# A change to a kernel

A Trainium2 kernel in Tile for eight cores. Each change is traced through the code before it is run; then its result is given, and at the end why.

## The inputs

From the reference program:

~~~python
kernel_name = 'mk_adj_resnorm_d4_adj_r2_aa7710'
~~~

The reference program's inputs, by name, type and shape, before any split over the cores:

~~~text
x: bfloat16 [64, 128, 128]
adj: bfloat16 [64, 128, 128]
L0_gnn_W: bfloat16 [128, 128]
L0_gnn_a: bfloat16 [256]
L1_gnn_W: bfloat16 [128, 128]
L1_gnn_a: bfloat16 [256]
L2_gnn_W_l: bfloat16 [128, 128]
L2_gnn_W_r: bfloat16 [128, 128]
L2_gnn_w_attn: bfloat16 [16]
L3_gnn_widths: bfloat16 [20]
L3_gnn_offsets: bfloat16 [20]
L3_gnn_w_in2f: bfloat16 [128, 128]
L3_gnn_fw1: bfloat16 [20, 128]
L3_gnn_fb1: bfloat16 [128]
L3_gnn_fw2: bfloat16 [128, 128]
L3_gnn_fb2: bfloat16 [128]
L3_gnn_ow1: bfloat16 [128, 128]
L3_gnn_ob1: bfloat16 [128]
L3_gnn_ow2: bfloat16 [128, 128]
L3_gnn_ob2: bfloat16 [128]
~~~

## The kernel

This version passes the check below. Parts that the changes do not touch are left out, as marked.

~~~python
import math
import numpy as np
from concourse import mybir
BF = mybir.dt.bfloat16
F32 = mybir.dt.float32
I32 = mybir.dt.int32
OP = mybir.AluOpType
AF = mybir.ActivationFunctionType
AX = mybir.AxisListType
G8 = ("core_a", "core_b", "hbm")
def input_shard_spec():
    return {"x": (G8, None, None), "adj": (G8, None, None)}
NS = 6
SWITCH = 4.0
BACKLOG = 3.0
XLAT, SLAT = 0.2, 0.08
TABLE = {AF.Exp: "E", AF.Tanh: "E", AF.Derivative_Erf: "G", AF.Softplus: "P", AF.Sin: "N"}
def is_ap(v):
    return hasattr(v, "ap") and hasattr(v, "tensor")
def region(a):
    dims = [tuple(d) for d in a.ap]
    ps, pn = dims[0]
    w = mybir.dt.size(a.dtype) if hasattr(mybir.dt, "size") else (4 if a.dtype in (F32, I32) else 2)
    p0, o = a.offset // ps, a.offset % ps
    n = sum((c - 1) * s for s, c in dims[1:]) + 1
    return (a.tensor.name, p0, p0 + pn, o * w, (o + n) * w)
def numel(a):
    n = 1
    for _, c in list(a.ap)[1:]:
        n *= c
    return n
class Op:
    def __init__(self, engs, calls, reads, writes, table=None, dma=0.0, name=""):
        self.engs, self.calls, self.reads, self.writes = engs, calls, reads, writes
        self.table, self.dma, self.name = table, dma, name
        self.preds, self.succs = set(), []
class Recorder:
    def __init__(self, nc):
        self.nc = nc
        self.real = {"V": nc.vector, "S": nc.scalar, "P": nc.gpsimd, "T": nc.tensor, "Y": nc.sync}
        self.ops = []
        self.group = None
    def eng(self, key):
        return Eng(self, key)
    def cost(self, e, fn, out, ins, args, kw):
        n = numel(out)
        if fn == "memset":
            return 0.1
        if e == "T":
# ... lines 50 to 63 left out
        elif fn in ("tensor_scalar", "tensor_copy"):
            rate = 0.26 if (sb and bf) else 0.52 if (sb or bf) else 1.042
        return nin * rate / 1000 + 0.066 + aps
    def call(self, key, fn, args, kw):
        aps = [a for a in args if is_ap(a)] + [v for k, v in kw.items() if is_ap(v) and k != "out"]
        if "out" in kw:
# ... lines 70 to 75 left out
            op = Op({key: 0.51 if key == "P" else 0.4}, [], reads, [region(out)], dma=dur, name=out.tensor.name)
        else:
# ... lines 78 to 83 left out
            engs = {e: self.cost(e, fn, out, ins, args, kw) for e in keys}
            op = Op(engs, [], reads, writes, name=fn + " " + out.tensor.name)
            op.table = next((TABLE[a] for a in args if isinstance(a, type(AF.Exp)) and a in TABLE), None) if key == "S" else None
        op.calls.append((fn, args, kw))
        self.add(op)
    def add(self, op):
        g = self.group
        if g is None:
            self.ops.append(op)
        elif not g:
            g.append(op)
            self.ops.append(op)
        else:
            h = g[0]
            for e in h.engs:
                h.engs[e] += op.engs[e]
            h.calls += op.calls
            h.reads += op.reads
            h.writes += op.writes
    def grp(self):
        import contextlib
        @contextlib.contextmanager
        def cm():
            self.group = []
            yield
            self.group = None
        return cm()
    def special(self, eng, dur, reads, writes, fn, name):
        self.ops.append(Op({eng: dur}, [fn], [region(a) for a in reads], [region(a) for a in writes], name=name))
    def build(self):
        hist = {}
        for i, op in enumerate(self.ops):
# ... lines 116 to 126 left out
            for t, p0, p1, b0, b1 in ws:
                h = hist.setdefault(t, [])
                h[:] = [x for x in h if not (p0 <= x[2][0] and x[2][1] <= p1 and b0 <= x[2][2] and x[2][3] <= b1)]
                h.append((i, True, (p0, p1, b0, b1)))
            for t, p0, p1, b0, b1 in rs:
                hist.setdefault(t, []).append((i, False, (p0, p1, b0, b1)))
            for j in op.preds:
                self.ops[j].succs.append(i)
        for op in reversed(self.ops):
            d = min(op.engs.values()) + (op.dma + 1.6 if op.dma else 0)
            op.rank = d + max([self.ops[k].rank + XLAT for k in op.succs], default=0.0)
    def schedule(self, switch=SWITCH, backlog=BACKLOG):
        ops = self.ops
        n = len(ops)
        left = [len(o.preds) for o in ops]
        ready = [0.0] * n
        fin = [0.0] * n
        on = [None] * n
        free = {"V": 0.0, "S": 0.0, "P": 0.0, "T": 0.0, "Y": 0.0}
        cand = {e: set() for e in free}
        table = None
        dmafree = 0.0
        order = []
        def rdy(i, e):
            return max([0.0] + [fin[j] + (SLAT if on[j] == e and not ops[j].dma else XLAT) for j in ops[i].preds])
        for i in range(n):
            if not left[i]:
                for e in ops[i].engs:
                    cand[e].add(i)
        rcache = {}
        while len(order) < n:
            best = None
            for e, cs in cand.items():
                if not cs:
                    continue
                st = {}
                for i in cs:
                    k = (i, e)
                    if k not in rcache:
                        rcache[k] = rdy(i, e)
                    st[i] = max(free[e], rcache[k])
                if e == "P":
                    own = [i for i in cs if "V" not in ops[i].engs]
                    flex = [i for i in cs if "V" in ops[i].engs]
                    now = min([st[i] for i in cs])
                    load = max(0.0, free["V"] - now) + sum(
                        ops[i].engs["V"] for i in cand["V"] if rcache.get((i, "V"), 0.0) <= now + 0.5
                    )
                    pool = list(own)
                    if load >= backlog:
                        pool += flex
                    if not pool:
                        continue
                    m = min(st[i] for i in pool)
                    near = [i for i in pool if st[i] <= m + 0.05]
                    no = [i for i in near if i in own]
                    pick = max(no, key=lambda i: ops[i].rank) if no else min(near, key=lambda i: (ops[i].rank, i))
                else:
                    m = min(st.values())
                    near = [i for i in cs if st[i] <= m + 0.05]
                    pick = max(
                        near,
                        key=lambda i: (
                            ops[i].rank - (switch if e == "S" and ops[i].table not in (None, table) else 0.0),
                            -i,
                        ),
                    )
                key = (st[pick], e)
                if best is None or key < best[0]:
                    best = (key, pick, e)
            if best is None:
                backlog = -1.0
                continue
            (t, _), i, e = best
            op = ops[i]
            if e == "S" and op.table not in (None, table):
                t += 1.28
                table = op.table
# ... lines 205 to 209 left out
            if op.dma:
                d0 = max(t + 1.03, dmafree)
                dmafree = d0 + op.dma
                fin[i] = dmafree + 0.95 - XLAT
            for q in ops[i].engs:
                cand[q].discard(i)
            order.append((t, len(order), i, e))
            for k in op.succs:
                left[k] -= 1
                if not left[k]:
                    for q in ops[k].engs:
                        cand[q].add(k)
        self.span = max(fin)
        self.busy = {e: sum(ops[i].engs[e] for _, _, i, x in order if x == e) for e in free}
        self.order = order
        return order
    def emit(self):
        for _, _, i, e in self.order:
            for c in self.ops[i].calls:
                if callable(c):
                    c()
                    continue
                fn, args, kw = c
                if e == "S" and fn == "tensor_copy":
                    fn = "copy"
                getattr(self.real[e], fn)(*args, **kw)
class Eng:
    def __init__(self, rec, key):
        self.__dict__.update(rec=rec, key=key)
    def __getattr__(self, fn):
        return lambda *args, **kw: self.rec.call(self.key, fn, args, kw)
def kernel(tc, ins, outs):
    nc = tc.nc
    x_d, adj_d, out_d = ins["x"], ins["adj"], outs[0]
    R = Recorder(nc)
    V, S, P, T, Y_, VP, VS = (R.eng(k) for k in ("V", "S", "P", "T", "Y", "VP", "VS"))
    import contextlib
    es = contextlib.ExitStack()
    with es:
        cp = es.enter_context(tc.sbuf_pool(name="const", bufs=1))
        wp = es.enter_context(tc.sbuf_pool(name="work", bufs=1))
        pp = es.enter_context(tc.psum_pool(name="ps", bufs=1))
        def ct(name, shape, dt):
            return cp.tile(shape, dt, name=name, tag=name)
        rings = {}
        def ring(pool, tag, shape, dt, bufs):
            if tag not in rings:
                rings[tag] = [[pool.tile(list(shape), dt, name=f"{tag}_{k}", tag=f"{tag}_{k}") for k in range(bufs)], 0]
            r = rings[tag]
            r[1] += 1
            return r[0][(r[1] - 1) % len(r[0])]
        def wt(tag, shape, dt, bufs=1):
            return ring(wp, tag, shape, dt, bufs)
        def pm(shape=(128, 512), dt=F32):
            t = ring(pp, "m", (128, 512), F32, 2)[:]
            if dt == BF:
                t = t.bitcast(BF)
            n = 1
            for v in shape[1:]:
                n *= v
            t = t[:, :n]
            if len(shape) == 3:
                t = t.rearrange("p (a b) -> p a b", a=shape[1])
            elif len(shape) == 4:
                t = t.rearrange("p (a b c) -> p a b c", a=shape[1], b=shape[2])
            return t
        def pa(shape, tag):
            return ring(pp, tag, shape, F32, 1)
        def ph():
            return ring(pp, "h", (128, 1024), F32, 2)
        def mm(out, lhsT, rhs, start=True, stop=True):
            T.matmul(out, lhsT, rhs, start=start, stop=stop)
        def const_table(name, arr):
            d = nc.inline_tensor(arr.astype(np.float32), name=name + "_c")
            t = ct(name, list(arr.shape), BF)
            P.dma_start(out=t[:], in_=d[:, :])
            return t
        def load(eng, name, shape, src):
            t = ct(name, shape, BF)
            eng.dma_start(out=t[:], in_=src)
            return t
        def row(src, p):
            n = 1
            for v in src.shape:
                n *= v
            if len(src.shape) == 2:
                src = src.rearrange("g f -> (g f)")
            return src.rearrange("(o e) -> o e", o=1).broadcast_to([p, n])
        pi = np.arange(128)[:, None]
        x0 = ct("x0", [128, 8, 128], BF)
        A = ct("A", [128, 8, 128], BF)
        ident = const_table("ident", np.eye(128))
# ... lines 302 to 316 left out
        Y_.dma_start(out=wo[:, 0, 0:20], in_=row(ins["L3_gnn_widths"][:], 128))
        Y_.dma_start(out=wo[:, 1, 0:20], in_=row(ins["L3_gnn_offsets"][:], 128))
        fw1x = ct("fw1x", [21, 128], BF)
        Y_.dma_start(out=fw1x[0:20, :], in_=ins["L3_gnn_fw1"][:, :])
        Y_.dma_start(out=fw1x[20:21, :], in_=row(ins["L3_gnn_fb1"][:], 1))
        fts = {}
        fpair = {}
        def gauss_load(b):
            if b % 2 == 0:
                fpair[b // 2] = wt("f", [128, 2, 4096], BF, bufs=2)
            fts[b] = fpair[b // 2][:, b % 2]
            for q in range(4):
                P.dma_start(
                    out=fts[b][32 * q : 32 * q + 32, :], in_=row(adj_d[b, 32 * q : 32 * q + 32, :], 32)
                )
        gauss_load(0)
        W1 = load(Y_, "W1", [128, 128], ins["L1_gnn_W"][:, :])
        a1 = load(Y_, "a1", [128, 2], ins["L1_gnn_a"][:].rearrange("(t f) -> f t", t=2))
        gauss_load(1)
        Wl = load(Y_, "Wl", [128, 128], ins["L2_gnn_W_l"][:, :])
        Wr = load(Y_, "Wr", [128, 128], ins["L2_gnn_W_r"][:, :])
        wB = load(Y_, "wB", [128, 16], row(ins["L2_gnn_w_attn"][:], 128))
        gauss_load(2)
        gauss_load(3)
        win = load(Y_, "win", [128, 128], ins["L3_gnn_w_in2f"][:, :])
        fw2 = load(Y_, "fw2", [128, 128], ins["L3_gnn_fw2"][:, :])
        fb2B = load(Y_, "fb2B", [128, 128], row(ins["L3_gnn_fb2"][:], 128))
        ow1 = load(Y_, "ow1", [128, 128], ins["L3_gnn_ow1"][:, :])
        ow2 = load(Y_, "ow2", [128, 128], ins["L3_gnn_ow2"][:, :])
        ob1 = load(Y_, "ob1", [128, 1], ins["L3_gnn_ob1"][:].rearrange("(f o) -> f o", o=1))
        ob2B = load(Y_, "ob2B", [128, 128], row(ins["L3_gnn_ob2"][:], 128))
        fw2B = ct("fw2B", [128, 128, 128], BF)
        ones = ct("ones", [128, 128], BF)
        V.memset(ones[:], 1.0)
        halfpi = ct("halfpi", [128, 1], F32)
        V.memset(halfpi[:], math.pi / 2)
        mhalf = ct("mhalf", [128, 8], F32)
        V.memset(mhalf[:], -0.5)
        def transp(src, name):
            ps = pm((128, 128), BF)
            T.transpose(ps[:], src, ident[:])
            t = ct(name, [128, 128], BF)
            V.tensor_copy(t[:], ps[:])
            return t
        def wrep(WT, a, t, name):
            ps = pm((128, 128))
            mm(ps[:], WT[:], a[:, t : t + 1].broadcast_to([128, 128]))
            r = ct(name, [128, 128], BF)
            V.tensor_copy(r[:], ps[:])
            return r
# ... lines 367 to 375 left out
        K = {}
        def consts_l3():
# ... lines 378 to 393 left out
            for q in range(4):
                V.tensor_scalar(
                    fw1p[:, :, q, :], ps[:].rearrange("p (c g) -> p c g", c=4), qf[:, q : q + 1], None, OP.mult
                )
            K.update(gs=gs, gb=gb, fw1p=fw1p)
        def consts_l1():
            W1T = transp(W1[:], "W1T")
            K["w1i"] = wrep(W1T, a1, 0, "w1i")
            K["w1j"] = wrep(W1T, a1, 1, "w1j")
# ... lines 403 to 421 left out
        AT = ct("AT", [128, 8, 128], BF)
        rcT = ct("rcT", [128, 8, 128], BF)
# ... lines 424 to 427 left out
        x2 = x2_
        x3 = x0
        def transpose_g(src, g0, n, tag):
            ps = pm((128, n * 128), BF)
            for k in range(n):
                T.transpose(ps[:, k * 128 : k * 128 + 128], src[:, g0 + k, :], ident[:])
            t = (st_ if n == 4 else wt)(tag, [128, n, 128], BF, bufs=2)
            VS.tensor_copy(t[:], ps[:].rearrange("p (g q) -> p g q", g=n))
            return t
        def rsqrt_dve(v, n):
# ... lines 438 to 446 left out
            return y
        def layer_norm(s, n, out, newton=False):
            st = wt("st", [128, 4, 6], F32, bufs=2)
            for k in range(n):
                V.bn_stats(st[:, k, :], s[:, k, :])
            sm = wt("sm", [128, 4, 2], F32, bufs=2)
            V.tensor_tensor(sm[:, :n], st[:, :n, 1:3], st[:, :n, 4:6], OP.add)
            dm = wt("dm", [128, 4], F32, bufs=2)
            V.tensor_tensor(dm[:, :n], st[:, :n, 1], st[:, :n, 4], OP.subtract)
            V.tensor_tensor(dm[:, :n], dm[:, :n], dm[:, :n], OP.mult)
            V.scalar_tensor_tensor(dm[:, :n], sm[:, :n, 1], 1.0 / 32, dm[:, :n], OP.mult, OP.add)
            V.tensor_scalar(dm[:, :n], dm[:, :n], 0.25, 1e-5, OP.mult, OP.add)
            mean = wt("mean", [128, 4], F32, bufs=2)
            V.tensor_scalar(mean[:, :n], sm[:, :n, 0], 0.5, None, OP.mult)
            if newton:
                rs = rsqrt_dve(dm, n)
            else:
                rs = wt("rs", [128, 4], F32, bufs=2)
                P.tensor_tensor(rs[:, :n], dm[:, :n], mhalf[:, :n], OP.pow)
            for k in range(n):
                V.tensor_scalar(
                    out[:, k, :], s[:, k, :], mean[:, k : k + 1], rs[:, k : k + 1], OP.subtract, OP.mult
                )
        def prep(h):
            g0 = 4 * h
            sl = slice(g0, g0 + 4)
            ps = pm((128, 512), BF)
            for k in range(4):
                T.transpose(ps[:, k * 128 : k * 128 + 128], A[:, g0 + k, :], ident[:])
            V.tensor_copy(AT[:, sl, :], ps[:].rearrange("p (g q) -> p g q", g=4))
            V.tensor_scalar(m15[:, sl], A[:, sl], 0.0, -1e15, OP.is_le, OP.mult)
            V.tensor_scalar(m30[:, sl], A[:, sl], 0.0, -1e30, OP.is_equal, OP.mult)
            V.scalar_tensor_tensor(A2[:, sl], A[:, sl], 0.0, A[:, sl], OP.is_equal, OP.add)
        def prep_rc():
            rt = st_("rt", [128, 8, 128], F32, bufs=1)
            V.scalar_tensor_tensor(rt[:], AT[:], -1.0, AT[:], OP.mult, OP.max)
            V.tensor_scalar(rt[:], rt[:], 5.0, None, OP.min)
            S.activation(rt[:], rt[:], AF.Sin, bias=halfpi[:], scale=-math.pi / 5)
            V.tensor_scalar(rcT[:], rt[:], 0.5, 0.5, OP.mult, OP.add)
        def gauss_act(b):
            f = fts[b]
            S.activation(f, f, AF.Derivative_Erf, bias=K["gb"][:], scale=K["gs"][:])
        def gauss_pair(p):
            f = fpair[p][:].rearrange("p a b -> p (a b)")
            S.activation(f, f, AF.Derivative_Erf, bias=K["gb"][:], scale=K["gs"][:])
        fwf = fw2B[:].rearrange("p g f -> p (g f)")
        scrs = [fwf[:, 2048 * k : 2048 * k + 2048] for k in range(8)]
        scrs += [wt("N", [128, 16, 128], BF, bufs=5)[:].rearrange("p a b -> p (a b)") for _ in range(3)]
        soff = {}
        top = [0]
        def st_(tag, shape, dt, bufs=1):
            n = 1
            for v in shape[1:]:
                n *= v
            w = n * (2 if dt == F32 else 1)
            w = (w + 15) // 16 * 16
            if tag not in soff:
                slots = []
                for _ in range(bufs):
                    if top[0] % 2048 + w > 2048:
                        top[0] = (top[0] // 2048 + 1) * 2048
                    slots.append(top[0])
                    top[0] += w
                assert top[0] <= 2048 * len(scrs), (tag, top[0])
                soff[tag] = [slots, 0]
            slots, cnt = soff[tag]
            soff[tag][1] += 1
            o = slots[cnt % bufs]
            ap = scrs[o // 2048][:, o % 2048 : o % 2048 + n * (2 if dt == F32 else 1)]
            if dt == F32:
                ap = ap.bitcast(F32)
            if len(shape) == 3:
                ap = ap.rearrange("p (a b) -> p a b", a=shape[1])
            return ap
# ... lines 521 to 572 left out
        def l1(h):
# ... lines 574 to 594 left out
            U = st_("U", [128, 4, 128], BF, bufs=2)
# ... lines 596 to 610 left out
            E = st_("E1", [128, 4, 128], BF, bufs=2)
# ... lines 612 to 628 left out
            V.tensor_tensor(s[:], s[:], xw[:].rearrange("p (g q) -> p g q", g=4), OP.add)
            V.scalar_tensor_tensor(s[:], s[:], 0.2, s[:], OP.mult, OP.max)
            V.tensor_tensor(s[:], s[:], x1[:, g0 : g0 + 4], OP.add)
            layer_norm(s, 4, x2[:, g0 : g0 + 4], True)
        Y = {}
        def l2(pr):
            g0 = 2 * pr
            xT = transpose_g(x2, g0, 2, "xT2")
            xTf = xT[:].rearrange("p g q -> p (g q)")
            grp = pm((128, 256))
            mm(grp[:], K["WrT"][:], xTf)
            grT = wt("grT", [128, 2, 128], BF, bufs=2)
            VS.tensor_copy(grT[:], grp[:].rearrange("p (g q) -> p g q", g=2))
            glp = pm((128, 256))
            mm(glp[:], K["WlT"][:], xTf)
            ngD = wt("ngD", [128, 2, 128, 2], BF, bufs=2)
            V.tensor_scalar(
                ngD[:],
                glp[:].rearrange("p (g q) -> p g q", g=2)[:, :, :, None].broadcast_to([128, 2, 128, 2]),
                -1.0,
                None,
                OP.mult,
            )
            g1p = pm((128, 256))
            for k in range(2):
                mm(g1p[:, k * 128 : k * 128 + 128], xT[:, k, :], K["WrT"][:])
            g1 = wt("g1", [128, 2, 8, 17], BF, bufs=2)
            V.memset(g1[:, :, :, 16:17], 1.0)
            VS.tensor_copy(g1[:, :, :, 0:16], g1p[:].rearrange("p (g h f) -> p g h f", g=2, h=8))
            yield
            ys = wt("ys", [128, 2, 8, 128], BF, bufs=2)
            for k in range(2):
                Dp = wt("Dp", [128, 128, 8], BF, bufs=2)
                P.tensor_tensor(
                    Dp[:],
                    ngD[:, k, :, 0:1].broadcast_to([128, 128, 8]),
                    K["nw"][:, None, :].broadcast_to([128, 128, 8]),
                    OP.mult,
                )
                for jh in range(2):
# ... lines 669 to 678 left out
                    for u in range(4):
                        j0 = 64 * jh + 16 * u
                        M = wt("M", [128, 16, 128], BF, bufs=3)
# ... lines 682 to 697 left out
                        OP.mult,
                    )
                yield
            nmx = wt("mx2", [128, 16], BF, bufs=2)
            V.tensor_reduce(nmx[:], ys[:].rearrange("p k h j -> p (k h) j"), AX.X, OP.max, negate=True)
            yield
            o = pm((128, 2, 8, 17))
            for k in range(2):
                tp = ph()
                with R.grp():
                  for hh in range(8):
                    t1 = tp[:, 128 * hh : 128 * hh + 128]
# ... lines 710 to 712 left out
                S.activation(eT[:].rearrange("p h i -> p (h i)"), tp[:], AF.Exp)
                with R.grp():
                  for hh in range(8):
                    mm(o[:, k, hh, :], eT[:, hh, :], g1[:, k, hh, :])
            r = wt("r2", [128, 2, 8], F32, bufs=2)
            V.reciprocal(r[:], o[:, :, :, 16])
            s = wt("s2", [128, 2, 128], F32, bufs=2)
            V.tensor_tensor(
                s[:].rearrange("p g (h f) -> p g h f", h=8),
                o[:, :, :, 0:16],
                r[:, :, :, None].broadcast_to([128, 2, 8, 16]),
                OP.mult,
            )
            V.scalar_tensor_tensor(s[:], s[:], 0.2, s[:], OP.mult, OP.max)
            V.tensor_tensor(s[:], s[:], x2[:, g0 : g0 + 2], OP.add)
            layer_norm(s, 2, x3[:, g0 : g0 + 2])
            xT3 = transpose_g(x3, g0, 2, "xT3")
            yp = pm((128, 256))
            for k in range(2):
                mm(yp[:, k * 128 : k * 128 + 128], xT3[:, k, :], win[:])
            yb = wt("yb", [128, 2, 128], BF, bufs=2)
            VS.tensor_copy(yb[:], yp[:].rearrange("p (g q) -> p g q", g=2))
            yc = wt("yc", [128, 2, 128], BF, bufs=2)
            V.tensor_tensor(yc[:], yb[:], K["cB"][:, None, :].broadcast_to([128, 2, 128]), OP.mult)
            Y[pr] = (yb, yc)
            yield
        SP = {}
        def l3s(b):
            if b % 2 == 0 and b >= 4:
                gauss_pair(b // 2)
            f = fts[b]
            for c in range(4):
                sp = wt("S", [128, 32, 128], BF, bufs=NS)
                SP[b, c] = sp
                for u in range(4):
                    hps = ph()
                    with R.grp():
                        for r in range(8):
                            rr = 8 * u + r
                            mm(
                                hps[:, r * 128 : r * 128 + 128],
                                f[:, rr * 128 : rr * 128 + 128],
                                K["fw1p"][:, c].rearrange("p q g -> p (q g)"),
                            )
                    S.activation(
                        sp[:].rearrange("p g (q r) -> p r q g", q=4)[:, 8 * u : 8 * u + 8],
                        hps[:].rearrange("p (r q g) -> p r q g", r=8, q=4),
                        AF.Softplus,
                        scale=math.sqrt(math.pi) / 2,
                    )
                    if u == 3 and c == 3 and b in (1, 3):
                        gauss_load(b + 3)
                        gauss_load(b + 4)
                    if u < 3:
                        yield
                for k in range(2):
                    VP.tensor_tensor(
                        sp[:, 16 * k : 16 * k + 16],
                        sp[:, 16 * k : 16 * k + 16],
                        rcT[:, b, None, :].broadcast_to([128, 16, 128]),
                        OP.mult,
                    )
                yield
        AG = {}
        def l3n(b):
            yb, yc = Y[b // 2]
            k = b % 2
            if k == 0:
                AG[b // 2] = wt("ag", [128, 2, 128], BF, bufs=2)
            a = pa((128, 128), "a")
            mm(a[:], rcT[:, b, :], yc[:, k, :], True, False)
            for c in range(8):
                N = wt("N", [128, 16, 128], BF, bufs=5)
                VP.tensor_tensor(
                    N[:], fw2B[:, 16 * c : 16 * c + 16], yb[:, k, None, :].broadcast_to([128, 16, 128]), OP.mult
                )
                with R.grp():
                  for g in range(16):
                    mm(a[:], SP[b, c // 2][:, 16 * (c % 2) + g, :], N[:, g, :], False, c == 7 and g == 15)
                if c < 7:
                    yield
            VS.tensor_copy(AG[b // 2][:, k, :], a[:])
            yield
        def l3f(pr):
            g0 = 2 * pr
            ag = AG[pr]
            agT = transpose_g(ag, 0, 2, "agT")
            hp = pm((128, 256))
            mm(hp[:], ow1[:], agT[:].rearrange("p g q -> p (g q)"))
            hs = wt("hs", [128, 2, 128], BF, bufs=2)
            S.activation(hs[:].rearrange("p g q -> p (g q)"), hp[:], AF.Softplus, bias=K["ob1f"][:])
            yield
            o = pm((128, 2, 128))
            mm(o[:], ident[:], K["c2B"][:, None, :].broadcast_to([128, 2, 128]), True, False)
            mm(o[:], ident[:], x3[:, g0 : g0 + 2], False, False)
            for k in range(2):
                mm(o[:, k, :], hs[:, k, :], ow2[:], False, k == 1)
            layer_norm(o, 2, fins[pr][:])
            yield
# ... lines 812 to 814 left out
        fins = [fin01[:, 0:2], fin01[:, 2:4], fin2[:], fin3[:]]
        def gather(src, n, g0):
            w = n * 128
            ev = wt("f", [128, 2, 4096], BF, bufs=2)[:, 0, : 8 * w].rearrange("p (r f) -> p r f", r=8)
            def issue():
                with tc.collective(replica_groups=[list(range(8))], shared_outs=[ev], sems=1) as cc:
                    (recv,) = cc.sems
                    cc.remote_dma_broadcast_einops(
                        ev, src[:].rearrange("p g q -> p (g q)"), remote_sem=recv, repeat="R p f -> S p R f"
                    )
                    cc.wait_inc(recv, 16, acquire=[ev])
            R.special("P", 5.0, [src[:]], [ev], issue, "gather")
            ov = out_d[:, :, :].rearrange("(r b) n f -> b n r f", r=8)
            evg = ev.rearrange("p r (g q) -> p g r q", g=n)
            for g in range(n):
                for h in range(2):
                    eng = nc.sync if h == 0 or n == 4 else nc.scalar
                    key = "Y" if h == 0 or n == 4 else "S"
                    def store(eng=eng, g=g, h=h):
                        eng.dma_start(out=ov[g0 + g, :, 4 * h : 4 * h + 4], in_=evg[:, g, 4 * h : 4 * h + 4])
                    R.special(key, 0.7, [ev], [], store, "store")
        def chain(*gs):
            for g in gs:
                yield from g
        prep(0)
        l0_a(0)
        prep(1)
# ... lines 842 to 845 left out
        consts_l1()
        gauss_act(0)
        gauss_act(1)
        prep_rc()
        sgen = chain(*(l3s(b) for b in range(8)))
        ngen = chain(*(n for p in range(4) for n in (l3n(2 * p), l3n(2 * p + 1), l3f(p))))
        def steps(g, n):
            for _ in range(n):
                if next(g, 0) == 0:
                    return
        l1(0)
        steps(sgen, 8)
        l1(1)
        steps(sgen, 8)
        gauss_pair(1)
        for c in range(8):
            Y_.dma_start(
                out=fwf[:, 2048 * c : 2048 * c + 2048], in_=row(ins["L3_gnn_fw2"][16 * c : 16 * c + 16, :], 128)
            )
        consts_l2()
        L2U = 22
        l2gen = chain(*(l2(p) for p in range(4)))
        steps(l2gen, L2U)
        lead = 0.25
        done = L2U
        sd = 16
        for q in range(32):
            tgt = int(min(4, 1 + lead + (q + 1) / 8 * (1 + lead * 0.3)) * L2U)
            for part in range(4):
                t = done + (tgt - done) * (part + 1) // 4 if part < 3 else tgt
                steps(l2gen, t - done)
                done = t
                if part % 2:
                    steps(ngen, 1)
# ... lines 880 to 882 left out
            if q % 8 == 7:
                steps(ngen, 2)
                pr = q // 8
                if pr == 1:
                    gather(fin01, 4, 0)
                elif pr == 2:
                    gather(fin2, 2, 4)
                elif pr == 3:
                    gather(fin3, 2, 6)
        R.build()
# ... lines 893 to 896 left out
~~~

## The check

Each version is built for the chip and then run in the instruction-level simulator with its race detector on. The run must end, and the outputs must be finite and agree with the reference within bounds. A version can fail by a data race, a semaphore race, a deadlock, NaN or inf, wrong values, a read of memory that it has not written, or a refusal by the build. The simulator fills memory that was never written with NaN and refuses most reads of bytes that still belong to an earlier tile. Tile gives a tile its slot at its first write; tiles of one tag take their slots in the order in which the code first writes them, while other ready work may be reordered; a deadlock over slots is found when the kernel is built. The race detector takes semaphore waits and drains, with what follows from them, as order. Queue order serves between TensorE's matmuls and transposes, except in the row-tile case below; on another engine it does not order a compute instruction's write after an earlier compute instruction's read, whatever the distance. It also counts as data races, when nothing orders them, two engines on one PSUM bank and 32-partition quadrant, reads included; two matmuls from different row tiles of one tiling mode into one bank and quadrant; and two Pool instructions in which different Q7 cores both read or both write the same 16 partitions, the cores being counted from each operand's start partition. A wait on an engine's compute instruction covers its earlier compute instructions. Most reads of SBUF or PSUM bytes last written under another tensor's name are refused, padding included.

## Change 1, to the kernel above

~~~diff
--- before.py
+++ after.py
@@ -11,19 +11,76 @@
 def input_shard_spec():
     return {"x": (G8, None, None), "adj": (G8, None, None)}
 NS = 6
-SWITCH = 4.0
-BACKLOG = 3.0
+NF = 3
+DIAG = (2, 5)
+ACT_N = {b: DIAG for b in range(8)}
+ALPHA, BETA = 1.0, 0.098
+WEIGHT = {
+    ('f', 0): 2.1,
+    ('f', 1): -4.8,
+    ('f', 2): -30.0,
+    ('f', 3): -129.7,
+    ('l1', 0): 8.4,
+    ('l1', 1): 3.1,
+    ('l2', 0): 13.3,
+    ('l2', 1): -10.9,
+    ('l2', 2): 8.5,
+    ('l2', 4): 3.7,
+    ('l2', 6): -0.5,
+    ('n', 0): 1.4,
+    ('n', 1): -0.4,
+    ('n', 2): 0.4,
+    ('n', 4): 13.8,
+    ('n', 5): 1.5,
+    ('n', 6): 2.3,
+    ('n', 7): 2.0,
+    ('s', 0): -13.5,
+    ('s', 1): -0.2,
+    ('s', 2): -8.4,
+    ('s', 3): 14.9,
+    ('s', 4): -4.5,
+    ('s', 5): 0.2,
+    ('s', 6): 0.2,
+    None: -5.0,
+    'c': -2.4,
+}
+SWITCH = 17.02
+BACKLOG = 2.07
+INF = 1e9
 XLAT, SLAT = 0.2, 0.08
 TABLE = {AF.Exp: "E", AF.Tanh: "E", AF.Derivative_Erf: "G", AF.Softplus: "P", AF.Sin: "N"}
 def is_ap(v):
     return hasattr(v, "ap") and hasattr(v, "tensor")
+class Gen:
+    def __init__(self, ring, name):
+        self.ring, self.name, self.slot, self.ops = ring, name, None, []
+class VAP:
+    def __init__(self, gen, like, steps=()):
+        self.gen, self.like, self.steps = gen, like, steps
+    def _step(self, fn):
+        return VAP(self.gen, fn(self.like), self.steps + (fn,))
+    def __getitem__(self, ix):
+        return self._step(lambda a: a[ix])
+    def rearrange(self, pat, **kw):
+        return self._step(lambda a: a.rearrange(pat, **kw))
+    def bitcast(self, dt):
+        return self._step(lambda a: a.bitcast(dt))
+    def __getattr__(self, k):
+        return getattr(self.like, k)
+    def real(self):
+        a = self.gen.ring[self.gen.slot][:]
+        for fn in self.steps:
+            a = fn(a)
+        return a
+def resolve(v):
+    return v.real() if isinstance(v, VAP) else v
 def region(a):
     dims = [tuple(d) for d in a.ap]
     ps, pn = dims[0]
     w = mybir.dt.size(a.dtype) if hasattr(mybir.dt, "size") else (4 if a.dtype in (F32, I32) else 2)
     p0, o = a.offset // ps, a.offset % ps
     n = sum((c - 1) * s for s, c in dims[1:]) + 1
-    return (a.tensor.name, p0, p0 + pn, o * w, (o + n) * w)
+    return (a.gen if isinstance(a, VAP) else a.tensor.name, p0, p0 + pn, o * w, (o + n) * w)
 def numel(a):
     n = 1
     for _, c in list(a.ap)[1:]:
@@ -34,12 +91,14 @@
         self.engs, self.calls, self.reads, self.writes = engs, calls, reads, writes
         self.table, self.dma, self.name = table, dma, name
         self.preds, self.succs = set(), []
+        self.tag = None
 class Recorder:
     def __init__(self, nc):
         self.nc = nc
         self.real = {"V": nc.vector, "S": nc.scalar, "P": nc.gpsimd, "T": nc.tensor, "Y": nc.sync}
         self.ops = []
         self.group = None
+        self.tag = None
     def eng(self, key):
         return Eng(self, key)
     def cost(self, e, fn, out, ins, args, kw):
@@ -87,6 +146,7 @@
         op.calls.append((fn, args, kw))
         self.add(op)
     def add(self, op):
+        op.tag = self.tag
         g = self.group
         if g is None:
             self.ops.append(op)
@@ -132,9 +192,30 @@
                 hist.setdefault(t, []).append((i, False, (p0, p1, b0, b1)))
             for j in op.preds:
                 self.ops[j].succs.append(i)
+        desc = {}
+        for op in reversed(self.ops):
+            m = 1 << op.i
+            for k in op.succs:
+                m |= desc[k]
+            desc[op.i] = m
+        for op in self.ops:
+            op.gens = {t[0] for t in op.reads + op.writes if isinstance(t[0], Gen)}
+            for g in op.gens:
+                g.ops.append(op.i)
+        for g in {g for op in self.ops for g in op.gens}:
+            first = self.ops[g.ops[0]]
+            for i in g.ops[1:]:
+                for j in self.ops[i].preds:
+                    if not (desc[first.i] >> j) & 1 and j not in first.preds and j < first.i:
+                        first.preds.add(j)
+                        self.ops[j].succs.append(first.i)
         for op in reversed(self.ops):
             d = min(op.engs.values()) + (op.dma + 1.6 if op.dma else 0)
             op.rank = d + max([self.ops[k].rank + XLAT for k in op.succs], default=0.0)
+        self.prioritise(ALPHA, BETA, WEIGHT)
+    def prioritise(self, alpha, beta, weight):
+        for op in self.ops:
+            op.pri = alpha * op.rank - beta * op.i + weight.get(op.tag, 0.0)
     def schedule(self, switch=SWITCH, backlog=BACKLOG):
         ops = self.ops
         n = len(ops)
@@ -154,6 +235,12 @@
                 for e in ops[i].engs:
                     cand[e].add(i)
         rcache = {}
+        slots, gleft = {}, {}
+        for o in ops:
+            for g in o.gens:
+                slots.setdefault(id(g.ring), [0.0] * len(g.ring))
+                gleft[g] = len(g.ops)
+                g.slot = None
         while len(order) < n:
             best = None
             for e, cs in cand.items():
@@ -164,7 +251,15 @@
                     k = (i, e)
                     if k not in rcache:
                         rcache[k] = rdy(i, e)
-                    st[i] = max(free[e], rcache[k])
+                    s0 = max(free[e], rcache[k])
+                    for g in ops[i].gens:
+                        if g.slot is None:
+                            s0 = max(s0, min(slots[id(g.ring)]))
+                    if s0 < INF:
+                        st[i] = s0
+                if not st:
+                    continue
+                cs = st
                 if e == "P":
                     own = [i for i in cs if "V" not in ops[i].engs]
                     flex = [i for i in cs if "V" in ops[i].engs]
@@ -180,14 +275,14 @@
                     m = min(st[i] for i in pool)
                     near = [i for i in pool if st[i] <= m + 0.05]
                     no = [i for i in near if i in own]
-                    pick = max(no, key=lambda i: ops[i].rank) if no else min(near, key=lambda i: (ops[i].rank, i))
+                    pick = max(no, key=lambda i: ops[i].pri) if no else min(near, key=lambda i: (ops[i].pri, i))
                 else:
                     m = min(st.values())
                     near = [i for i in cs if st[i] <= m + 0.05]
                     pick = max(
                         near,
                         key=lambda i: (
-                            ops[i].rank - (switch if e == "S" and ops[i].table not in (None, table) else 0.0),
+                            ops[i].pri - (switch if e == "S" and ops[i].table not in (None, table) else 0.0),
                             -i,
                         ),
                     )
@@ -195,6 +290,7 @@
                 if best is None or key < best[0]:
                     best = (key, pick, e)
             if best is None:
+                assert backlog >= 0, "no runnable op"
                 backlog = -1.0
                 continue
             (t, _), i, e = best
@@ -213,6 +309,14 @@
                 fin[i] = dmafree + 0.95 - XLAT
             for q in ops[i].engs:
                 cand[q].discard(i)
+            for g in op.gens:
+                sl = slots[id(g.ring)]
+                if g.slot is None:
+                    g.slot = sl.index(min(sl))
+                    sl[g.slot] = INF
+                gleft[g] -= 1
+                if not gleft[g]:
+                    sl[g.slot] = max(fin[k] for k in g.ops) + XLAT
             order.append((t, len(order), i, e))
             for k in op.succs:
                 left[k] -= 1
@@ -232,6 +336,8 @@
                 fn, args, kw = c
                 if e == "S" and fn == "tensor_copy":
                     fn = "copy"
+                args = [resolve(a) for a in args]
+                kw = {k: resolve(a) for k, a in kw.items()}
                 getattr(self.real[e], fn)(*args, **kw)
 class Eng:
     def __init__(self, rec, key):
@@ -261,7 +367,7 @@
         def wt(tag, shape, dt, bufs=1):
             return ring(wp, tag, shape, dt, bufs)
         def pm(shape=(128, 512), dt=F32):
-            t = ring(pp, "m", (128, 512), F32, 2)[:]
+            t = vring("m", (128, 512), 2)
             if dt == BF:
                 t = t.bitcast(BF)
             n = 1
@@ -276,7 +382,13 @@
         def pa(shape, tag):
             return ring(pp, tag, shape, F32, 1)
         def ph():
-            return ring(pp, "h", (128, 1024), F32, 2)
+            return vring("h", (128, 1024), 2)
+        vrings = {}
+        def vring(tag, shape, bufs):
+            if tag not in vrings:
+                vrings[tag] = [pp.tile(list(shape), F32, name=f"{tag}_{k}", tag=f"{tag}_{k}") for k in range(bufs)]
+            r = vrings[tag]
+            return VAP(Gen(r, tag), r[0][:])
         def mm(out, lhsT, rhs, start=True, stop=True):
             T.matmul(out, lhsT, rhs, start=start, stop=stop)
         def const_table(name, arr):
@@ -320,13 +432,10 @@
         Y_.dma_start(out=fw1x[0:20, :], in_=ins["L3_gnn_fw1"][:, :])
         Y_.dma_start(out=fw1x[20:21, :], in_=row(ins["L3_gnn_fb1"][:], 1))
         fts = {}
-        fpair = {}
         def gauss_load(b):
-            if b % 2 == 0:
-                fpair[b // 2] = wt("f", [128, 2, 4096], BF, bufs=2)
-            fts[b] = fpair[b // 2][:, b % 2]
+            fts[b] = wt("f", [128, 4096], BF, bufs=NF)[:]
             for q in range(4):
-                P.dma_start(
+                (P if b < 2 else Y_).dma_start(
                     out=fts[b][32 * q : 32 * q + 32, :], in_=row(adj_d[b, 32 * q : 32 * q + 32, :], 32)
                 )
         gauss_load(0)
@@ -337,7 +446,6 @@
         Wr = load(Y_, "Wr", [128, 128], ins["L2_gnn_W_r"][:, :])
         wB = load(Y_, "wB", [128, 16], row(ins["L2_gnn_w_attn"][:], 128))
         gauss_load(2)
-        gauss_load(3)
         win = load(Y_, "win", [128, 128], ins["L3_gnn_w_in2f"][:, :])
         fw2 = load(Y_, "fw2", [128, 128], ins["L3_gnn_fw2"][:, :])
         fb2B = load(Y_, "fb2B", [128, 128], row(ins["L3_gnn_fb2"][:], 128))
@@ -346,6 +454,7 @@
         ob1 = load(Y_, "ob1", [128, 1], ins["L3_gnn_ob1"][:].rearrange("(f o) -> f o", o=1))
         ob2B = load(Y_, "ob2B", [128, 128], row(ins["L3_gnn_ob2"][:], 128))
         fw2B = ct("fw2B", [128, 128, 128], BF)
+        dgs = [ct(f"dg{c}", [128, 16, 128], BF) for c in DIAG]
         ones = ct("ones", [128, 128], BF)
         V.memset(ones[:], 1.0)
         halfpi = ct("halfpi", [128, 1], F32)
@@ -396,6 +505,15 @@
                     fw1p[:, :, q, :], ps[:].rearrange("p (c g) -> p c g", c=4), qf[:, q : q + 1], None, OP.mult
                 )
             K.update(gs=gs, gb=gb, fw1p=fw1p)
+        def consts_diag():
+            fT = transp(fw2[:], "fw2T")
+            for k, c in enumerate(DIAG):
+                VP.tensor_tensor(
+                    dgs[k][:],
+                    ident[:, None, :].broadcast_to([128, 16, 128]),
+                    fT[:, 16 * c : 16 * c + 16, None].broadcast_to([128, 16, 128]),
+                    OP.mult,
+                )
         def consts_l1():
             W1T = transp(W1[:], "W1T")
             K["w1i"] = wrep(W1T, a1, 0, "w1i")
@@ -431,7 +549,7 @@
             ps = pm((128, n * 128), BF)
             for k in range(n):
                 T.transpose(ps[:, k * 128 : k * 128 + 128], src[:, g0 + k, :], ident[:])
-            t = (st_ if n == 4 else wt)(tag, [128, n, 128], BF, bufs=2)
+            t = st_(tag, [128, 4, 128], BF, bufs=2) if n == 4 else wt(tag, [128, 2, 128], BF, bufs=2)[:, :n]
             VS.tensor_copy(t[:], ps[:].rearrange("p (g q) -> p g q", g=n))
             return t
         def rsqrt_dve(v, n):
@@ -486,12 +604,10 @@
         def gauss_act(b):
             f = fts[b]
             S.activation(f, f, AF.Derivative_Erf, bias=K["gb"][:], scale=K["gs"][:])
-        def gauss_pair(p):
-            f = fpair[p][:].rearrange("p a b -> p (a b)")
-            S.activation(f, f, AF.Derivative_Erf, bias=K["gb"][:], scale=K["gs"][:])
         fwf = fw2B[:].rearrange("p g f -> p (g f)")
         scrs = [fwf[:, 2048 * k : 2048 * k + 2048] for k in range(8)]
-        scrs += [wt("N", [128, 16, 128], BF, bufs=5)[:].rearrange("p a b -> p (a b)") for _ in range(3)]
+        scrs += [wt("NA", [128, 16, 128], BF, bufs=2)[:].rearrange("p a b -> p (a b)") for _ in range(2)]
+        scrs += [wt("N", [128, 16, 128], BF, bufs=4)[:].rearrange("p a b -> p (a b)") for _ in range(1)]
         soff = {}
         top = [0]
         def st_(tag, shape, dt, bufs=1):
@@ -631,33 +747,32 @@
             V.tensor_tensor(s[:], s[:], x1[:, g0 : g0 + 4], OP.add)
             layer_norm(s, 4, x2[:, g0 : g0 + 4], True)
         Y = {}
-        def l2(pr):
-            g0 = 2 * pr
-            xT = transpose_g(x2, g0, 2, "xT2")
+        def l2(g0, n):
+            xT = transpose_g(x2, g0, n, "xT2")
             xTf = xT[:].rearrange("p g q -> p (g q)")
-            grp = pm((128, 256))
+            grp = pm((128, 128 * n))
             mm(grp[:], K["WrT"][:], xTf)
-            grT = wt("grT", [128, 2, 128], BF, bufs=2)
-            VS.tensor_copy(grT[:], grp[:].rearrange("p (g q) -> p g q", g=2))
-            glp = pm((128, 256))
+            grT = wt("grT", [128, 2, 128], BF, bufs=2)[:, :n]
+            VS.tensor_copy(grT[:], grp[:].rearrange("p (g q) -> p g q", g=n))
+            glp = pm((128, 128 * n))
             mm(glp[:], K["WlT"][:], xTf)
-            ngD = wt("ngD", [128, 2, 128, 2], BF, bufs=2)
+            ngD = wt("ngD", [128, 2, 128, 2], BF, bufs=2)[:, :n]
             V.tensor_scalar(
                 ngD[:],
-                glp[:].rearrange("p (g q) -> p g q", g=2)[:, :, :, None].broadcast_to([128, 2, 128, 2]),
+                glp[:].rearrange("p (g q) -> p g q", g=n)[:, :, :, None].broadcast_to([128, n, 128, 2]),
                 -1.0,
                 None,
                 OP.mult,
             )
-            g1p = pm((128, 256))
-            for k in range(2):
+            g1p = pm((128, 128 * n))
+            for k in range(n):
                 mm(g1p[:, k * 128 : k * 128 + 128], xT[:, k, :], K["WrT"][:])
-            g1 = wt("g1", [128, 2, 8, 17], BF, bufs=2)
+            g1 = wt("g1", [128, 2, 8, 17], BF, bufs=2)[:, :n]
             V.memset(g1[:, :, :, 16:17], 1.0)
-            VS.tensor_copy(g1[:, :, :, 0:16], g1p[:].rearrange("p (g h f) -> p g h f", g=2, h=8))
+            VS.tensor_copy(g1[:, :, :, 0:16], g1p[:].rearrange("p (g h f) -> p g h f", g=n, h=8))
             yield
-            ys = wt("ys", [128, 2, 8, 128], BF, bufs=2)
-            for k in range(2):
+            ys = wt("ys", [128, 2, 8, 128], BF, bufs=2)[:, :n]
+            for k in range(n):
                 Dp = wt("Dp", [128, 128, 8], BF, bufs=2)
                 P.tensor_tensor(
                     Dp[:],
@@ -698,11 +813,11 @@
                         OP.mult,
                     )
                 yield
-            nmx = wt("mx2", [128, 16], BF, bufs=2)
+            nmx = wt("mx2", [128, 16], BF, bufs=2)[:, : 8 * n]
             V.tensor_reduce(nmx[:], ys[:].rearrange("p k h j -> p (k h) j"), AX.X, OP.max, negate=True)
             yield
-            o = pm((128, 2, 8, 17))
-            for k in range(2):
+            o = pm((128, n, 8, 17))
+            for k in range(n):
                 tp = ph()
                 with R.grp():
                   for hh in range(8):
@@ -714,32 +829,37 @@
                 with R.grp():
                   for hh in range(8):
                     mm(o[:, k, hh, :], eT[:, hh, :], g1[:, k, hh, :])
-            r = wt("r2", [128, 2, 8], F32, bufs=2)
+            r = wt("r2", [128, 2, 8], F32, bufs=2)[:, :n]
             V.reciprocal(r[:], o[:, :, :, 16])
-            s = wt("s2", [128, 2, 128], F32, bufs=2)
+            s = wt("s2", [128, 2, 128], F32, bufs=2)[:, :n]
             V.tensor_tensor(
                 s[:].rearrange("p g (h f) -> p g h f", h=8),
                 o[:, :, :, 0:16],
-                r[:, :, :, None].broadcast_to([128, 2, 8, 16]),
+                r[:, :, :, None].broadcast_to([128, n, 8, 16]),
                 OP.mult,
             )
             V.scalar_tensor_tensor(s[:], s[:], 0.2, s[:], OP.mult, OP.max)
-            V.tensor_tensor(s[:], s[:], x2[:, g0 : g0 + 2], OP.add)
-            layer_norm(s, 2, x3[:, g0 : g0 + 2])
-            xT3 = transpose_g(x3, g0, 2, "xT3")
-            yp = pm((128, 256))
-            for k in range(2):
+            V.tensor_tensor(s[:], s[:], x2[:, g0 : g0 + n], OP.add)
+            layer_norm(s, n, x3[:, g0 : g0 + n], True)
+            xT3 = transpose_g(x3, g0, n, "xT3")
+            yp = pm((128, 128 * n))
+            for k in range(n):
                 mm(yp[:, k * 128 : k * 128 + 128], xT3[:, k, :], win[:])
-            yb = wt("yb", [128, 2, 128], BF, bufs=2)
-            VS.tensor_copy(yb[:], yp[:].rearrange("p (g q) -> p g q", g=2))
-            yc = wt("yc", [128, 2, 128], BF, bufs=2)
-            V.tensor_tensor(yc[:], yb[:], K["cB"][:, None, :].broadcast_to([128, 2, 128]), OP.mult)
-            Y[pr] = (yb, yc)
+            ytp = pm((128, 128 * n))
+            mm(ytp[:], win[:], xT3[:].rearrange("p g q -> p (g q)"))
+            yT = wt("yT", [128, 2, 128], BF, bufs=2)[:, :n]
+            VS.tensor_copy(yT[:], ytp[:].rearrange("p (g q) -> p g q", g=n))
+            yb = wt("yb", [128, 2, 128], BF, bufs=2)[:, :n]
+            VS.tensor_copy(yb[:], yp[:].rearrange("p (g q) -> p g q", g=n))
+            yc = wt("yc", [128, 2, 128], BF, bufs=2)[:, :n]
+            V.tensor_tensor(yc[:], yb[:], K["cB"][:, None, :].broadcast_to([128, n, 128]), OP.mult)
+            for k in range(n):
+                Y[g0 + k] = (yb[:, k], yc[:, k], yT[:, k])
             yield
         SP = {}
         def l3s(b):
-            if b % 2 == 0 and b >= 4:
-                gauss_pair(b // 2)
+            if b >= 2:
+                gauss_act(b)
             f = fts[b]
             for c in range(4):
                 sp = wt("S", [128, 32, 128], BF, bufs=NS)
@@ -760,9 +880,8 @@
                         AF.Softplus,
                         scale=math.sqrt(math.pi) / 2,
                     )
-                    if u == 3 and c == 3 and b in (1, 3):
-                        gauss_load(b + 3)
-                        gauss_load(b + 4)
+                    if u == 3 and c == 3 and b + NF < 8:
+                        gauss_load(b + NF)
                     if u < 3:
                         yield
                 for k in range(2):
@@ -775,17 +894,33 @@
                 yield
         AG = {}
         def l3n(b):
-            yb, yc = Y[b // 2]
+            yb, yc, yT = Y[b]
             k = b % 2
             if k == 0:
                 AG[b // 2] = wt("ag", [128, 2, 128], BF, bufs=2)
             a = pa((128, 128), "a")
-            mm(a[:], rcT[:, b, :], yc[:, k, :], True, False)
+            mm(a[:], rcT[:, b, :], yc, True, False)
             for c in range(8):
-                N = wt("N", [128, 16, 128], BF, bufs=5)
-                VP.tensor_tensor(
-                    N[:], fw2B[:, 16 * c : 16 * c + 16], yb[:, k, None, :].broadcast_to([128, 16, 128]), OP.mult
-                )
+                if c in ACT_N[b]:
+                    N = wt("NA", [128, 16, 128], BF, bufs=2)
+                    dg = dgs[DIAG.index(c)]
+                    for u in range(2):
+                        hps = ph()
+                        with R.grp():
+                            for v in range(2):
+                                g0 = 8 * u + 4 * v
+                                mm(
+                                    hps[:, 512 * v : 512 * v + 512],
+                                    yT,
+                                    dg[:, g0 : g0 + 4, :].rearrange("p g f -> p (g f)"),
+                                )
+                        S.copy(N[:, 8 * u : 8 * u + 8, :].rearrange("p g f -> p (g f)"), hps[:])
+                else:
+                    N = wt("N", [128, 16, 128], BF, bufs=4)
+                    i0 = 16 * c
+                    VP.tensor_tensor(
+                        N[:], fw2B[:, i0 : i0 + 16], yb[:, None, :].broadcast_to([128, 16, 128]), OP.mult
+                    )
                 with R.grp():
                   for g in range(16):
                     mm(a[:], SP[b, c // 2][:, 16 * (c % 2) + g, :], N[:, g, :], False, c == 7 and g == 15)
@@ -815,7 +950,7 @@
         fins = [fin01[:, 0:2], fin01[:, 2:4], fin2[:], fin3[:]]
         def gather(src, n, g0):
             w = n * 128
-            ev = wt("f", [128, 2, 4096], BF, bufs=2)[:, 0, : 8 * w].rearrange("p (r f) -> p r f", r=8)
+            ev = wt("f", [128, 4096], BF, bufs=NF)[:, : 8 * w].rearrange("p (r f) -> p r f", r=8)
             def issue():
                 with tc.collective(replica_groups=[list(range(8))], shared_outs=[ev], sems=1) as cc:
                     (recv,) = cc.sems
@@ -834,8 +969,12 @@
                         eng.dma_start(out=ov[g0 + g, :, 4 * h : 4 * h + 4], in_=evg[:, g, 4 * h : 4 * h + 4])
                     R.special(key, 0.7, [ev], [], store, "store")
         def chain(*gs):
-            for g in gs:
-                yield from g
+            for tag, g in gs:
+                while True:
+                    R.tag = tag
+                    if next(g, 0) == 0:
+                        break
+                    yield
         prep(0)
         l0_a(0)
         prep(1)
@@ -847,30 +986,33 @@
         gauss_act(0)
         gauss_act(1)
         prep_rc()
-        sgen = chain(*(l3s(b) for b in range(8)))
-        ngen = chain(*(n for p in range(4) for n in (l3n(2 * p), l3n(2 * p + 1), l3f(p))))
+        sgen = chain(*((("s", b), l3s(b)) for b in range(8)))
+        ngen = chain(*(n for p in range(4) for n in (
+            (("n", 2 * p), l3n(2 * p)), (("n", 2 * p + 1), l3n(2 * p + 1)), (("f", p), l3f(p)))))
+        groups = [(0, 1), (1, 1), (2, 2), (4, 2), (6, 2)]
+        l2gen = chain(*((("l2", g0), l2(g0, n)) for g0, n in groups))
         def steps(g, n):
             for _ in range(n):
                 if next(g, 0) == 0:
                     return
+        R.tag = ("l1", 0)
         l1(0)
         steps(sgen, 8)
+        R.tag = ("l1", 1)
         l1(1)
         steps(sgen, 8)
-        gauss_pair(1)
+        R.tag = "c"
         for c in range(8):
             Y_.dma_start(
                 out=fwf[:, 2048 * c : 2048 * c + 2048], in_=row(ins["L3_gnn_fw2"][16 * c : 16 * c + 16, :], 128)
             )
         consts_l2()
-        L2U = 22
-        l2gen = chain(*(l2(p) for p in range(4)))
-        steps(l2gen, L2U)
-        lead = 0.25
-        done = L2U
+        consts_diag()
+        steps(l2gen, 26)
+        done = 26
         sd = 16
         for q in range(32):
-            tgt = int(min(4, 1 + lead + (q + 1) / 8 * (1 + lead * 0.3)) * L2U)
+            tgt = int(26 + (q + 1) / 8 * 22 + 5)
             for part in range(4):
                 t = done + (tgt - done) * (part + 1) // 4 if part < 3 else tgt
                 steps(l2gen, t - done)
@@ -883,6 +1025,7 @@
             if q % 8 == 7:
                 steps(ngen, 2)
                 pr = q // 8
+                R.tag = ("g", pr)
                 if pr == 1:
                     gather(fin01, 4, 0)
                 elif pr == 2:
~~~

### Trace

1. Hunks, in diff order.
- Constants: `NF = 3`, `DIAG = (2, 5)`, weights, `SWITCH`, `BACKLOG`, `INF`.
- `Gen`/`VAP`/`resolve`: PSUM views whose slot is picked later. `region` keys on the generation.
- `add`: tags on ops.
- `build`: `desc` masks, extra preds for a generation's first op, `pri`.
- `schedule`: slots per ring. `emit`: resolves views.
- `pm`/`ph` move to `vring` (tags m_0..1, h_0..1).
- `gauss_load`: tag "f" goes from 2 pair tiles to 3 single tiles `[128, 4096]`; loads from 2 on go to Sync; `gauss_load(3)` is removed at the start.
- `dgs`, `consts_diag`; scratch now takes two "NA" tiles and one "N".
- `l2(g0, n)`, with `yT` and `Y` per graph.
- `l3s`: `gauss_act(b)` for b >= 2, `gauss_load(b + NF)`.
- `l3n`: chunks 2 and 5 come through PSUM.
- `gather`: its `ev` comes from the ring of three.
- Driver: tags, groups, l2 targets.

2. VAP mechanics. Does a VAP pass `is_ap`? `__getattr__` forwards `ap`, `tensor`, `dtype` and `offset` to `like`, so `region` and `numel` work. `real()` replays the steps on `ring[slot][:]`, and `emit` resolves args and kw. Closures from `special` hold only SBUF and DRAM views. The mechanics hold. `op.i` is used in `build`; its assignment is not printed, since part of that loop is left out.

3. Is slot reuse ordered? The first op of a generation sets `sl[g.slot] = INF`, and only `gleft[g] == 0` frees it. A new generation's first op is therefore appended to `order` after all ops of the old one, and `emit` follows that order. Tile then tracks the same physical tile, so PSUM reuse is ordered.

4. Can the slot search stick at `assert backlog >= 0`? Added preds satisfy `j < first.i`, so every edge goes upward and no cycle arises. An "h" generation is one matmul group followed by one ScalarE op, whose earlier preds are moved ahead of the group. `yp` and `ytp` each end in one copy. In `l2`, `o` holds one "m" slot while its later matmuls need only "h" slots. No cycle is found here, though the remaining body of `schedule` is partly left out.

5. The new matmuls. `yT` is bf16 `[128, 128]`, and `dg[:, g0 : g0 + 4, :]` gives 512 moving columns. `hps[:, 512 * v : 512 * v + 512]` in fp32 is 2048 bytes, one bank, which meets the Trainium skill's PSUM page rule that one matmul output is at most one bank. The ScalarE copy leaves PSUM to bf16 in SBUF. The value is the sum over f' of yT[f', j]·ident[f', f]·fw2[g, f'] = yb[j, f]·fw2[g, f], the product the other branch forms. `dgs` is written by `consts_diag` before any `l3n` step. Legal and equal.

6. Banks: m is 2, h is 2 × 2, a is 1, e is 1, in all 8 of 8, as before. SBUF growth: f falls by 8192, N/NA rises by 4096, dg by 8192, yT by 1024, fw2T by 256, net 5376 bytes per partition. The total cannot be formed from the printed lines.

7. Is `Y[b]` ready for `l3n(b)`? Groups of one graph cost roughly 12 l2 steps and groups of two roughly 21. Three groups need about 45; at q = 7 the target is 26 + 22 + 5 = 53. Four need about 66; at q = 15 it is 97. The entries exist in time.

8. Ring "f" by hand. Calls 0, 1, 2 are loads 0, 1, 2 into f_0, f_1, f_2. In `l3s(b)`, at c = 3, u = 3, the reads of `fts[b]` have been recorded, then `gauss_load(b + NF)` follows: b = 0 loads 3 into f_0, b = 1 loads 4 into f_1, b = 2 loads 5 into f_2, b = 3 loads 6 into f_0, b = 4 loads 7 into f_1. Each overwrites a graph whose reads are already recorded. The loads themselves are sound.

9. The gathers take the same ring. Once load 7 is recorded, the first `gather(fin01, 4, 0)` is call 8, slot 8 % 3 = 2: f_2, which holds graph 5. Here w = 512 and `[:, : 8 * w]` covers all 4096 columns. Question: has `l3s(5)` recorded its last read when the gather is recorded at q = 15?

10. Progress at q = 15. `ngen` has 8 yields per `l3n` and 2 per `l3f`, 18 per pair. The printed steps are 2 per q plus 2 at `q % 8 == 7`, so 36 by then: graphs 0 to 3 and both `l3f`. This consumes S tiles 0 to 15. The lines that step `sgen` are left out, but `NS = 6` bounds them: S tile m reuses the slot of m − 6, and in the passing code tile 22 must not be recorded before graph 4's tile 16 is read, or `l3n(4)` would multiply the wrong tile. So at most tiles 0 to 21 are recorded. Graph 5 owns tiles 20 to 23; its c = 2 and c = 3 at least are still to come. The 16-step start and four steps per S tile suggest about 80, with graph 5 not begun.

11. Does the lower side offer an escape? The old gather was the fifth call of a ring of two pairs, slot 0, half 0, so it overwrote graph 4 only; passing there needed graph 4's reads recorded by q = 15, which fits the range of step 10. If `sgen` were instead behind, load 7 would not be recorded and the call would land on f_1, still graph 4 in use. Either position of `sgen` loses live data.

12. What do the later reads see? `ev` is a real view of f_2, and `R.special` records a write of its whole region. Later matmuls `f[:, rr * 128 : rr * 128 + 128]` of graph 5, and `gauss_act(5)` if it is still to come, are recorded after that write. `build` and Tile order them as readers of the gather's output. There is no race and no unwritten byte: same tensor, finite bf16 layer-norm values from eight cores. They take the place of the Gaussian features of `adj[5]`.

13. Effect: Softplus of fw1p against those values, times `rcT`, enters `a` for graph 5 on every core, then `l3f(2)` and a layer norm. A half or all of the filter weights for that graph are unrelated to its adjacency. The second gather (slot 0, graph 6, q = 23) and third (slot 1, graph 7, end) look clear of live reads at the same pace.

14. Weighing: slots in PSUM, diagonal matmuls and l2 groups close. The certain fault, on the bound from `NS`, is the first gather landing on graph 5's feature tile before its reads. All accesses are ordered and finite, so the forecast is wrong values. An unprinted total of SBUF is a smaller risk.

Verdict before the run: it gives wrong values (chance of passing: 13 in 100).

### Result

The version read memory that it had not written, or went out of bounds.

~~~text
concourse.bass_interp.WorkerFailure: Worker process crashed during simulation: 1 (exit code 1), 2 (exit code 1), 3 (exit code 1), 4 (exit code 1), 5 (exit code 1), 6 (exit code 1), 7 (exit code 1), 8 (exit code 1)
Worker 1 raised RuntimeError: Attempt to read data for psum tensor m_0_136 (id: 1) accessed memory that's uninitialized
(The other workers' errors are in this exception's `raised`, and on stderr.)
~~~

## Trying a fix

The message reports an unwritten read of PSUM tile m_0. `VAP` defines no `broadcast_to`, so in `l2` the `ngD` input's `broadcast_to([128, n, 128, 2])` goes through `__getattr__` to `like`, a real view of `r[0]`, which is m_0. `region` keys it by tensor name, so the op lacks the edge from `glp`'s matmul and can be emitted before m_0 is written; `resolve` leaves it alone. The change's `VAP` set this off. A repair must keep the generation through the broadcast; a method there serves every caller. Steps 9 and 10 found a second fault: all three f tiles are live at q = 15. By q = 23 `l3n(5)` is recorded, and the old second gather already required graph 6's reads. The first gather therefore belongs there.

~~~diff
--- before.py
+++ after.py
@@ -66,4 +66,6 @@
     def bitcast(self, dt):
         return self._step(lambda a: a.bitcast(dt))
+    def broadcast_to(self, shape):
+        return self._step(lambda a: a.broadcast_to(shape))
     def __getattr__(self, k):
         return getattr(self.like, k)
@@ -1027,7 +1029,6 @@
                 pr = q // 8
                 R.tag = ("g", pr)
-                if pr == 1:
+                if pr == 2:
                     gather(fin01, 4, 0)
-                elif pr == 2:
                     gather(fin2, 2, 4)
                 elif pr == 3:
~~~

The `ngD` read now carries its generation, follows the matmul of `glp` and resolves to the same slot. The gathers take f_2, f_0 and f_1 once graphs 5, 6 and 7 have recorded their reads. No memory is added. The slot schedule changes because the `glp` generation holds its slot longer. Left-out lines might use another forwarded view method, or reuse `fin01` before q = 23; both seem unlikely, so a pass is more likely than not. Chance of passing: 77 in 100.

The patched version passed the check.

The pass confirms that `broadcast_to` cures the unwritten read; the patched version was not run on a chip. No run tested the gather move alone. "Steps 9 and 10 found a second fault" is unproven: it rests on left-out lines that step `sgen`, as does "all three f tiles are live at q = 15". The move gives up the first gather's earlier place. `__getattr__` still forwards any other missing method, another place to mend.

## Why change 1 failed

Unwritten PSUM may not be read: the rule comes from the check and the message. Before the change `pm` returned a view of a real ring tile, so write and read carried one tensor name and `build` found the edge between them.

On a chip the product would be read from the wrong place or time, and the Trainium skill's PSUM page says that old contents persist between kernels.

The trace in hindsight. Step 2 failed. It listed the fields that `__getattr__` forwards, wrote that `real()` replays the steps, and closed with "The mechanics hold". It assumed that every method called on a view is recorded; comparing the methods `VAP` defines with those called on `pm` results shows the one that escapes. Step 3's reuse argument misses that reader, which is not among `g.ops`, and step 14's claim that slots in PSUM close falls with it.

Steps 9 to 14 called the first gather's harm to graph 5 certain. That rested on a bound from `NS`, with the lines that step `sgen` left out, and on the untested assumption that such an overwrite would exceed the bounds. The failing run stopped before any values were compared, and the patched version moved the gather, so neither run bears the forecast out.

Step 7 miscounts: at q = 15 the target is 26 + 44 + 5 = 75, not 97. The conclusion survives, since by the step's own estimate four groups need about 66.

To carry over. When a change replaces real access patterns with a proxy that resolves later, list every method called on the proxy and check that each one that yields a view returns a proxy; fields that only describe the shape or dtype may be forwarded. A catch-all `__getattr__` can hand back a view bound to the placeholder, losing both the slot and the dependency.
